# A change to a kernel

A Trainium2 kernel in raw Bass. Each change is traced through the code before it is run; then its result is given, and at the end why.

## The inputs

The reference program's inputs, by name, type and shape:

~~~text
x: float32 [8192, 128]
adj: float32 [8192, 8192]
L0_gnn_N: float32 [8192, 128]
L0_gnn_W_in: float32 [128, 128]
L0_gnn_b_in: float32 [128]
L0_gnn_g1: float32 [256]
L0_gnn_be1: float32 [256]
L0_gnn_W1: float32 [512, 256]
L0_gnn_b1: float32 [512]
L0_gnn_g2: float32 [512]
L0_gnn_be2: float32 [512]
L0_gnn_W2: float32 [128, 512]
L0_gnn_b2: float32 [128]
L1_gnn_weight: float32 [128, 128]
L1_gnn_bias: float32 [128]
~~~

## The kernel

This version passes the check below. Parts that the changes do not touch are left out, as marked.

~~~python
from contextlib import ExitStack
import concourse.bass as bass
from concourse import mybir
F32 = mybir.dt.float32
F32R = mybir.dt.float32r
ALU = mybir.AluOpType
ACT = mybir.ActivationFunctionType
P = 128
D = 128
NODES = 8192
H = 512
EPS = 1e-5
SLOPE = 0.01
BANK = 512
GROUP = 2048
GROUPS = NODES // GROUP
BANKS = GROUP // BANK
TILES = NODES // P
CHUNK = BANK // P
CHUNKS = NODES // BANK
RING = 4
TURNS = TILES // RING
KT = 2 * D // P
QT = H // P
HALF = GROUP // 2
HALVES = 2
PAIRS = 4
SPLIT = (1,)
NT_PIECE = 4
SCRATCH = 1024
def gnn_kernel(nc, adjT, x_rows, n_rows, nT, w_inT, b_in, g1, be1, w1T, b1, g2, be2, w2T, b2,
               weight, bias, out_rows):
    with ExitStack() as ctx:
        top = [-(-nc.sbuf_base // 64) * 64]
        def at(name, shape, dt=F32, offset=None):
            size = 4
            for n in shape[1:]:
                size *= n
            if offset is None:
                offset = top[0]
                top[0] += -(-size // 32) * 32
            return nc.alloc_sbuf_tensor_at(name, shape, dt, offset=offset)
        ring = at("ring", [P, RING, GROUP])
# ... lines 44 to 51 left out
        nTs = hid[:, :, 1, :]
        degacc = [hid[:, 4 * b:4 * b + 4, 2, :] for b in range(2)]
# ... lines 54 to 56 left out
        def x1_chunk(c):
            return hid[:, bass.ds(c, 1), 2, :].squeeze(1)
        def x1_tile(c, i):
            return hid[:, bass.ds(c, 1), 2, i * D:(i + 1) * D].squeeze(1)
        def x_tile(c, i):
            return hid[:, bass.ds(c, 1), 3, i * D:(i + 1) * D].squeeze(1)
        def ring_half(s, h):
            return ring[:, s, h * HALF:(h + 1) * HALF].rearrange("p (a b) -> p a b", b=BANK)
# ... lines 65 to 75 left out
        n_parts = at("n_parts", [P, 2, 2, BANK], F32R, offset=work + 20 * BANK)
# ... lines 77 to 85 left out
        g1_s = at("g1_s", [P, KT])
        be1_s = at("be1_s", [P, KT])
# ... lines 88 to 114 left out
        acc = ctx.enter_context(nc.psum_tensor("acc", [P, BANKS, BANK], F32))
        ps = [ctx.enter_context(nc.psum_tensor(f"ps{i}", [P, BANK], F32)) for i in range(4)]
        def sem(name):
            return ctx.enter_context(nc.semaphore(name))
        win_in, w_in_l, xn_in, stored = (
            sem(n) for n in ("win_in", "w_in_l", "xn_in", "stored"))
        x_in = [sem(f"x_in{i}") for i in range(4)]
        nT_in = [sem(f"nT_in{i}") for i in range(CHUNKS // NT_PIECE)]
        xn_first = [sem(f"xn_first{c}") for c in range(4)]
        adj_in = [sem(f"adj_in{s}") for s in range(RING)]
        const_ok, ident_ok = sem("const_ok"), sem("ident_ok")
        ln_part, ln_var, ln_rstd, ln_shift = sem("ln_part"), sem("ln_var"), sem("ln_rstd"), sem("ln_shift")
        rows_norm, rows_turned, turned_kept, mh_made, mh_kept = (
            sem(n) for n in ("rows_norm", "rows_turned", "turned_kept", "mh_made", "mh_kept"))
        staged, tile_summed, deg_added = sem("staged"), sem("tile_summed"), sem("deg_added")
        hi_staged, lo_staged, hi_split, lo_split = (
            sem(n) for n in ("hi_staged", "lo_staged", "hi_split", "lo_split"))
        m2n_kept, deg_made, deg_kept, bn1_seen = (
            sem(n) for n in ("m2n_kept", "deg_made", "deg_kept", "bn1_seen"))
        xn_made = sem("xn_made")
        dve_step, pool_step = sem("dve_step"), sem("pool_step")
        m2n_hi_ok, m2n_lo_ok, w1_hi_ok, w1_lo_ok, n_hi_ok, n_lo_ok, n_used = (
            sem(n) for n in ("m2n_hi_ok", "m2n_lo_ok", "w1_hi_ok", "w1_lo_ok", "n_hi_ok",
                             "n_lo_ok", "n_used"))
        bn_var, bn_rstd, shift_ok, cvec_made, scaled_ok = (
            sem(n) for n in ("bn_var", "bn_rstd", "shift_ok", "cvec_made", "scaled_ok"))
        z_made, z_biased, h_kept, h_seen = sem("z_made"), sem("z_biased"), sem("h_kept"), sem("h_seen")
        y_made, y_biased, y_kept, y_turned, x1_made = sem("y_made"), sem("y_biased"), sem("y_kept"), sem("y_turned"), sem("x1_made")
        deg_final, d_ok = sem("deg_final"), sem("d_ok")
        ln2_var, ln2_rstd, ln2_shift = sem("ln2_var"), sem("ln2_rstd"), sem("ln2_shift")
        rows2_norm, rows2_turned, turned2_kept, sup_made, hi_kept, lo_kept = (
            sem(n) for n in ("rows2_norm", "rows2_turned", "turned2_kept", "sup_made", "hi_kept", "lo_kept"))
        bias_added = sem("bias_added")
        staged2, split_hi, split_lo, half_summed = (
            sem(n) for n in ("staged2", "split_hi", "split_lo", "half_summed"))
        sum_kept, sum_turned, out_made = sem("sum_kept"), sem("sum_turned"), sem("out_made")
        PASS = GROUPS * TILES
        x_pieces = ((0, 2), (2, 4), (4, 10), (10, CHUNKS))
        def cols(t, n=1):
            return bass.ds(t, n)
        block = ctx.enter_context(nc.Block())
        @block.sync
        def _(sp):
            xr_d = x_rows.rearrange("p (c j) -> p c j", j=BANK)
            def load_x(i):
                a, b = x_pieces[i]
                sp.dma_start(xr[:, a:b, :], xr_d[:, a:b, :]).then_inc(x_in[i], 16)
            def load_tile(tile, s):
                sp.dma_start(ring[:, s, :], adjT[tile]).then_inc(adj_in[s], 16)
            load_x(0)
            sp.dma_start(w_in_s[:, :], w_inT).then_inc(win_in, 16)
            sp.dma_start(b_in_s[:, :], b_in.partition_broadcast(P)).then_inc(win_in, 16)
            load_tile(0, 0)
            load_x(1)
            load_tile(1, 1)
            load_tile(2, 2)
            load_x(2)
            load_tile(3, 3)
            def next_turn(k):
                for s in range(RING):
                    sp.wait_ge(tile_summed, RING * (k - 1) + s + 1)
                    sp.wait_ge(deg_added, RING * (k - 1) + s + 1)
                    load_tile(RING * k + s, s)
            next_turn(1)
            load_x(3)
            with sp.Fori(2, TURNS // 2) as k:
                next_turn(k)
            sp.dma_start(w1_s[:, :, :], w1T.rearrange("(k p) h -> p k h", p=P)).then_inc(w_in_l, 16)
            sp.dma_start(w2_s[:, :, :], w2T.rearrange("(k p) h -> p k h", p=P)).then_inc(w_in_l, 16)
            sp.dma_start(w_s[:, :], weight).then_inc(w_in_l, 16)
            sp.dma_start(bias_s[:, :], bias.partition_broadcast(P)).then_inc(w_in_l, 16)
            for dst, src in ((g1_s, g1), (be1_s, be1), (b1_s, b1), (g2_s, g2), (be2_s, be2), (b2_s, b2)):
                sp.dma_start(dst[:, :], src).then_inc(w_in_l, 16)
            with sp.Fori(TURNS // 2, TURNS) as k:
                next_turn(k)
            for i, a in enumerate(range(0, CHUNKS, NT_PIECE)):
                next_turn(TURNS + 2 * i)
                sp.dma_start(nTs[:, a:a + NT_PIECE, :], nT.rearrange("p (c j) -> p c j", j=BANK)[
                    :, a:a + NT_PIECE, :]).then_inc(nT_in[i], 16)
                next_turn(TURNS + 2 * i + 1)
            with sp.Fori(TURNS + 2 * CHUNKS // NT_PIECE, PASS // RING) as k:
                next_turn(k)
            for s in range(RING):
                sp.wait_ge(tile_summed, PASS - RING + s + 1)
                sp.wait_ge(deg_added, PASS - RING + s + 1)
                load_tile(s, s)
            for c in range(4):
                sp.wait_ge(y_made, c + 1)
                sp.dma_start(x1_chunk(c), xr_d[:, c, :]).then_inc(xn_first[c], 16)
                sp.dma_start(hid[:, c, 3, :], n_rows.rearrange("p (c j) -> p c j", j=BANK)[:, c, :])\
                    .then_inc(xn_first[c], 16)
            with sp.Fori(1, PASS // RING) as k:
                for s in range(RING):
                    sp.wait_ge(split_lo, HALVES * (RING * (k - 1) + s + 1))
                    load_tile(RING * k + s, s)
            with sp.Fori(0, CHUNKS) as c:
                sp.wait_ge(out_made, c + 1)
                sp.dma_start(out_rows.rearrange("p (c j) -> p c j", j=BANK)[:, bass.ds(c, 1), :].squeeze(1),
                             x1_chunk(c)).then_inc(stored, 16)
            sp.wait_ge(stored, 16 * CHUNKS)
        @block.gpsimd
        def _(pool):
            pool.memset(ident[:, :], 0.0).then_inc(const_ok, 1)
            pool.memset(ones[:, :], 1.0).then_inc(const_ok, 1)
            pool.memset(mhalf[:, :], -0.5).then_inc(const_ok, 1)
            pool.wait_ge(const_ok, 3)
            pool.affine_select(out=ident[:, :], in_=ident[:, :], compare_op=ALU.not_equal, fill=1.0,
                               base=0, pattern=[[-1, P]], channel_multiplier=1).then_inc(ident_ok, 1)
            def row_scales(c, var, rstd, shift):
                at4 = cols(CHUNK * c, CHUNK)
                pool.wait_ge(var, c + 1)
                pool.tensor_tensor(ln_rs[:, at4], ln_ve[:, at4], mhalf[:, :], ALU.pow).then_inc(rstd, 1)
                pool.wait_ge(rstd, c + 1)
                pool.tensor_tensor(ln_sh[:, at4], ln_neg[:, at4], ln_rs[:, at4], ALU.mult).then_inc(shift, 1)
            with pool.Fori(0, CHUNKS) as c:
                row_scales(c, ln_var, ln_rstd, ln_shift)
            for k in range(KT):
                pool.wait_ge(bn_var, k + 1)
                pool.tensor_tensor(bn_rs[:, k:k + 1], bn_ve[:, k:k + 1], mhalf[:, 0:1], ALU.pow).then_inc(bn_rstd, 1)
            pool.wait_ge(deg_final, 1)
            with pool.Fori(0, CHUNKS) as c:
                at4 = cols(CHUNK * c, CHUNK)
                pool.tensor_tensor(dinv[:, at4], deg[:, at4], mhalf[:, :], ALU.pow).then_inc(pool_step, 1)
            pool.wait_ge(bn_var, KT + 1)
            pool.tensor_tensor(bn_rs[:, :], bn_ve[:, :], mhalf[:, 0:QT], ALU.pow).then_inc(bn_rstd, 1)
            def add_rows(c):
                if isinstance(c, int) and c < 4:
                    pool.wait_ge(xn_first[c], 32)
                else:
                    pool.wait_ge(xn_in, 32 * (c - 3))
                pool.tensor_tensor(x1_chunk(c), x1_chunk(c), hid[:, cols(c), 3, :].squeeze(1),
                                   ALU.add).then_inc(xn_made, 1)
            add_rows(0)
            add_rows(1)
# ... lines 249 to 255 left out
            row_scales(CHUNKS - 1, ln2_var, ln2_rstd, ln2_shift)
            pool.wait_ge(rows2_norm, CHUNKS * CHUNK)
            with pool.Fori(0, CHUNKS) as c:
                for i in range(CHUNK):
                    pool.tensor_tensor(x1_tile(c, i), x1_tile(c, i), bias_s[:, :], ALU.add).then_inc(bias_added, 1)
        @block.scalar
        def _(act):
            def normalise(c, rows, shift, done, turned, tiles=CHUNK):
                act.wait_ge(shift, c + 1)
                if turned is not None:
                    act.wait_ge(turned, c)
                for i in range(CHUNK):
                    t = CHUNK * c + i
                    act.activation(hn[:, i, :], rows(c, i), ACT.Relu, bias=ln_sh[:, cols(t)],
                                   scale=ln_rs[:, cols(t)]).then_inc(done, 1)
            def mh_tile(t, s):
                return hid[:, cols(t), 0, s * D:(s + 1) * D].squeeze(1)
            def feed_tile(g, k, s, first=False):
                tile = TILES * g + RING * k + s
                if not first:
                    act.wait_ge(tile_summed, tile - RING + 1)
                if s not in SPLIT:
                    act.activation(stage[:, s, :], mh_tile(k, s), ACT.Copy).then_inc(staged, 1)
                    return
                act.activation(stage_hi[:, s, :], mh_tile(k, s), ACT.Copy).then_inc(hi_staged, 1)
                act.wait_ge(adj_in[s], 16 * (TURNS * g + k + 1))
                for h in range(HALVES):
                    act.activation(first_halves[h][0], ring_half(s, h), ACT.Copy).then_inc(hi_split, 1)
            def first_turn(k, first=False, ahead=True):
                act.wait_ge(mh_kept, k + 1)
                for s in range(RING):
                    feed_tile(0, k, s, first)
                    if s == 2 and ahead:
                        normalise(k + 2, x_tile, ln_shift, rows_norm, rows_turned)
            def keep_group(g):
                act.wait_ge(tile_summed, TILES * (g + 1))
                for j in range(BANKS):
                    act.activation(m2nT[:, bass.ds(GROUP * g + BANK * j, BANK)], acc[:, j, :],
                                   ACT.Copy).then_inc(m2n_kept, 1)
            normalise(0, x_tile, ln_shift, rows_norm, None)
# ... lines 296 to 302 left out
            def split_m2n(c):
                act.wait_ge(m2n_kept, c + 1)
                act.activation(parts[:, c, 3, :], m2nT[:, c * BANK:(c + 1) * BANK], ACT.Copy)\
                    .then_inc(m2n_hi_ok, 1)
            def split_w1(k):
                act.wait_ge(shift_ok, k + 1)
                act.activation(w1_parts[k][:, 0, :], w1_s[:, k, :], ACT.Copy,
                               scale=bn_s[:, k:k + 1]).then_inc(w1_hi_ok, 1)
            def split_n(c, b):
                if not isinstance(c, int) or c >= 2:
                    act.wait_ge(n_used, c - 1)
                act.activation(n_parts[:, b, 0, :], nTs[:, cols(c), :].squeeze(1), ACT.Copy).then_inc(n_hi_ok, 1)
            for g in range(1, GROUPS):
                feed_tile(g, 0, 0)
# ... lines 317 to 334 left out
            def keep_z(c):
                for q in range(QT):
                    act.wait_ge(z_made, QT * c + q + 1)
                    act.activation(hid[:, cols(c), q, :].squeeze(1), ps[q][:, :], ACT.Identity,
                                   bias=c1[:, q:q + 1]).then_inc(z_biased, 1)
# ... lines 340 to 344 left out
            keep_z(CHUNKS - 1)
            def keep_y(c, first=False):
                act.wait_ge(y_made, c + 1)
                if not first:
                    act.wait_ge(y_turned, c)
                act.activation(yT[:, :], ps[2][:, :], ACT.Identity, bias=c2[:, 0:1]).then_inc(y_biased, 1)
                if isinstance(c, int) and c < 4:
                    return
                act.wait_ge(xn_made, c)
                act.dma_start(x1_chunk(c), x_rows.rearrange("p (c j) -> p c j", j=BANK)[
                    :, cols(c), :].squeeze(1)).then_inc(xn_in, 16)
                act.dma_start(hid[:, cols(c), 3, :].squeeze(1), n_rows.rearrange("p (c j) -> p c j", j=BANK)[
                    :, cols(c), :].squeeze(1)).then_inc(xn_in, 16)
            def keep_hi(c):
                act.wait_ge(sup_made, c + 1)
                for i in range(CHUNK):
                    act.activation(parts[:, cols(c), 0, i * D:(i + 1) * D].squeeze(1),
                                   ps[3][:, i * D:(i + 1) * D], ACT.Copy,
                                   scale=dsc[:, cols(CHUNK * c + i)]).then_inc(hi_kept, 1)
            act.wait_ge(scaled_ok, 2)
            keep_y(0, first=True)
# ... lines 366 to 372 left out
            normalise(2, x1_tile, ln2_shift, rows2_norm, rows2_turned)
            def split_tile(g, k, s, first=False):
                tile = TILES * g + RING * k + s
                if not first:
                    act.wait_ge(half_summed, HALVES * (tile - RING + 1))
                for n, to in enumerate((stage_hi, stage_lo)):
                    act.activation(to[:, s, :], parts[:, cols(k), n, s * D:(s + 1) * D].squeeze(1).bitcast(F32),
                                   ACT.Copy).then_inc(staged2, 1)
                act.wait_ge(adj_in[s], 16 * (TURNS * (GROUPS + g) + k + 1))
                for h in range(HALVES):
                    pair = HALVES * (s % 2) + h
                    if not (first and s < 2):
                        act.wait_ge(half_summed, HALVES * tile + h - PAIRS + 1)
                    act.activation(halves[:, pair, 0], ring_half(s, h), ACT.Copy).then_inc(split_hi, 1)
            def made_turn(k, first=False, y=True, norm=True, support=True):
                act.wait_ge(lo_kept, CHUNK * (k + 1))
                split_tile(0, k, 0, first)
                if support:
                    keep_hi(k + 1)
                split_tile(0, k, 1, first)
                split_tile(0, k, 2, first)
                split_tile(0, k, 3, first)
                if y:
                    keep_y(k + 4)
                if norm:
                    normalise(k + 3, x1_tile, ln2_shift, rows2_norm, rows2_turned)
# ... lines 399 to 405 left out
            def keep_sums(g):
                act.wait_ge(half_summed, HALVES * TILES * (g + 1))
                for j in range(BANKS):
                    if g:
                        act.wait_ge(sum_turned, BANKS * (g - 1) + j + 1)
                    act.activation(sumT[:, j, :], acc[:, j, :], ACT.Copy).then_inc(sum_kept, 1)
# ... lines 412 to 421 left out
        def _(dve):
            steps = [0]
            def step(ins):
                steps[0] += 1
                ins.then_inc(dve_step, 1)
                dve.wait_ge(dve_step, steps[0])
            def plain():
                dve.wait_ge(const_ok, 3)
            def carry():
                dve.tensor_copy(tick[:, :], ones[:, :])
            def row_stats(c, rows, part, var, first=False):
                plain()
                for i in range(CHUNK):
                    last = dve.bn_stats(ln_bn[:, i, :], rows(c, i))
                last.then_inc(part, 1)
                dve.wait_ge(part, 3 * c + 1)
                carry()
                for i in range(CHUNK):
                    last = dve.bn_aggr(ln_mv[:, i, :], ln_bn[:, i, :])
                last.then_inc(part, 1)
                dve.wait_ge(part, 3 * c + 2)
                at4 = cols(CHUNK * c, CHUNK)
                dve.tensor_scalar(ln_neg[:, at4], ln_mv[:, :, 0], -1.0, None, ALU.mult).then_inc(part, 1)
                dve.tensor_scalar(ln_ve[:, at4], ln_mv[:, :, 1], EPS, None, ALU.add).then_inc(var, 1)
                dve.wait_ge(part, 3 * c + 3)
                dve.wait_ge(var, c + 1)
            def keep_turned(c):
                dve.wait_ge(rows_turned, c + 1)
                if not isinstance(c, int) or c:
                    dve.wait_ge(mh_made, c)
                dve.tensor_copy(hT[:, :], ps[0][:, :]).then_inc(turned_kept, 1)
            def keep_mh(c):
                dve.wait_ge(mh_made, c + 1)
                dve.tensor_tensor(hid[:, cols(c), 0, :].squeeze(1).rearrange("p (i d) -> p i d", d=D),
                                  ps[1][:, :].rearrange("p (i d) -> p i d", d=D),
                                  b_in_s[:, :].unsqueeze(1).broadcast_to([P, CHUNK, D]),
                                  ALU.add).then_inc(mh_kept, 1)
            def add_tile(g, k, s):
                tile, sums = TILES * g + RING * k + s, degacc[g % 2]
                dve.wait_ge(adj_in[s], 16 * (TURNS * g + k + 1))
                if isinstance(k, int) and k == 0 and s == 0:
                    if g >= 2:
                        dve.wait_ge(deg_made, g - 1)
                    dve.tensor_copy(sums, ring[:, s, :].rearrange("p (a b) -> p a b", b=BANK)).then_inc(deg_added, 1)
                else:
                    if s in SPLIT:
                        dve.wait_ge(hi_staged, TURNS * g + k + 1)
                        dve.tensor_tensor(stage_lo1[:, s, :], hid[:, cols(k), 0, s * D:(s + 1) * D].squeeze(1),
                                          stage_hi[:, s, :].bitcast(F32), ALU.subtract).then_inc(lo_staged, 1)
                        for h in range(HALVES):
                            dve.wait_ge(hi_split, HALVES * (TURNS * g + k) + h + 1)
                            dve.tensor_tensor(first_halves[h][1], ring_half(s, h),
                                              first_halves[h][0].bitcast(F32), ALU.subtract).then_inc(lo_split, 1)
                    dve.wait_ge(deg_added, tile)
                    dve.tensor_tensor(sums, sums, ring[:, s, :].rearrange("p (a b) -> p a b", b=BANK),
                                      ALU.add).then_inc(deg_added, 1)
            dve.wait_ge(x_in[0], 16)
            row_stats(0, x_tile, ln_part, ln_var)
            row_stats(1, x_tile, ln_part, ln_var)
            dve.wait_ge(win_in, 32)
            keep_turned(0)
            keep_mh(0)
            dve.wait_ge(x_in[1], 16)
            row_stats(2, x_tile, ln_part, ln_var)
            def first_turn(k, make=True, stats=True):
                if make:
                    keep_turned(k + 1)
                for s in range(RING):
                    add_tile(0, k, s)
                    if s == 1 and make:
                        keep_mh(k + 1)
                if stats:
                    row_stats(k + 3, x_tile, ln_part, ln_var)
            def keep_degrees(g):
                dve.wait_ge(deg_made, g + 1)
                dve.tensor_copy(deg[:, bass.ds(GROUP // P * g, GROUP // P)],
                                ps[2][:, 0:GROUP // P]).then_inc(deg_kept, 1)
            def m2n_stats(c):
                dve.wait_ge(m2n_kept, c + 1)
                dve.bn_stats(bn1_st[:, 1, c, :], m2nT[:, c * BANK:(c + 1) * BANK]).then_inc(bn1_seen, 1)
            def nT_stats(c):
                dve.bn_stats(bn1_st[:, 0, c, :], nTs[:, c, :]).then_inc(bn1_seen, 1)
            first_turn(0)
            dve.wait_ge(x_in[2], 16)
            with dve.Fori(1, x_pieces[3][0] - 3) as k:
                first_turn(k)
            dve.wait_ge(x_in[3], 16)
            with dve.Fori(x_pieces[3][0] - 3, CHUNKS - 3) as k:
                first_turn(k)
            first_turn(CHUNKS - 3, stats=False)
            first_turn(CHUNKS - 2, stats=False)
            first_turn(CHUNKS - 1, make=False, stats=False)
            def rest_of_m2n(c):
                dve.wait_ge(m2n_hi_ok, c + 1)
                dve.wait_ge(bn1_seen, (0 if c < BANKS else CHUNKS) + c + 1)
                dve.tensor_tensor(m2n_lo[:, c * BANK:(c + 1) * BANK], m2nT[:, c * BANK:(c + 1) * BANK],
                                  parts[:, c, 3, :].bitcast(F32), ALU.subtract).then_inc(m2n_lo_ok, 1)
            def rest_of_n(c, b):
                dve.wait_ge(n_hi_ok, c + 1)
                dve.tensor_tensor(n_parts[:, b, 1, :], nTs[:, cols(c), :].squeeze(1),
                                  n_parts[:, b, 0, :].bitcast(F32), ALU.subtract).then_inc(n_lo_ok, 1)
            def bn_moments(st, k, count):
                step(dve.bn_aggr(bn_mv[:, k, :], st[:, k, :, :].rearrange("p c s -> p (c s)")))
                dve.tensor_scalar(bn_ve[:, k:k + 1], bn_mv[:, k, 1:2], EPS, None, ALU.add).then_inc(count, 1)
            def bn_shift(k, gamma, beta, rstd):
                dve.wait_ge(bn_rstd, rstd)
                step(dve.tensor_tensor(bn_s[:, k], bn_rs[:, k], gamma[:, k], ALU.mult))
                step(dve.tensor_tensor(bn_ms[:, k], bn_mv[:, k, 0], bn_s[:, k], ALU.mult))
                dve.tensor_tensor(bn_t[:, k], beta[:, k], bn_ms[:, k], ALU.subtract).then_inc(shift_ok, 1)
            def rest_of_w1(k):
                dve.wait_ge(w1_hi_ok, k + 1)
                dve.scalar_tensor_tensor(out=w1_parts[k][:, 1, :], in0=w1_s[:, k, :], scalar=bn_s[:, k:k + 1],
                                         in1=w1_parts[k][:, 0, :].bitcast(F32), op0=ALU.mult,
                                         op1=ALU.subtract).then_inc(w1_lo_ok, 1)
            for g in range(1, GROUPS):
                for s in range(RING):
# ... lines 538 to 543 left out
                for k in range(2, 3 + CHUNKS // 2):
                    for s in range(RING):
                        add_tile(g, k, s)
                        if k == 2:
                            rest_of_m2n(BANKS * (g - 1) + s)
                        elif g == 1 and s % 2:
                            c = 2 * (k - 3) + s // 2
                            if c % NT_PIECE == 0:
                                dve.wait_ge(nT_in[c // NT_PIECE], 16)
                            nT_stats(c)
                if g == 2:
                    dve.wait_ge(w_in_l, 16 * 10)
                    dve.wait_ge(bn1_seen, CHUNKS + BANKS * 2)
                    bn_moments(bn1_st, 0, bn_var)
                    bn_shift(slice(0, 1), g1_s, be1_s, 1)
                with dve.Fori(3 + CHUNKS // 2, TURNS) as k:
                    for s in range(RING):
                        add_tile(g, k, s)
                if g == 2:
                    rest_of_w1(0)
            for c in range(2):
                rest_of_n(c, c)
            keep_degrees(GROUPS - 1)
            for j in range(BANKS):
                m2n_stats(BANKS * (GROUPS - 1) + j)
            dve.wait_ge(bn1_seen, 2 * CHUNKS)
            bn_moments(bn1_st, 1, bn_var)
            bn_shift(slice(1, 2), g1_s, be1_s, 2)
            rest_of_w1(1)
            dve.wait_ge(cvec_made, 1)
            dve.tensor_tensor(c1[:, :], acc[:, 0, 0:QT], b1_s[:, :], ALU.add).then_inc(scaled_ok, 1)
            for j in range(BANKS):
                rest_of_m2n(BANKS * (GROUPS - 1) + j)
            dve.wait_ge(deg_kept, GROUPS)
            step(dve.tensor_scalar(dzero[:, :], deg[:, :], 0.0, None, ALU.is_equal))
            dve.tensor_tensor(deg[:, :], deg[:, :], dzero[:, :], ALU.add).then_inc(deg_final, 1)
            def leaky(u):
                return dve.scalar_tensor_tensor(out=u, in0=u, scalar=SLOPE, in1=u, op0=ALU.mult, op1=ALU.max)
            def keep_h(c):
                for q in range(QT + 1):
                    if q < QT:
                        dve.wait_ge(z_biased, QT * c + q + 1)
                        leaky(hid[:, cols(c), q, :].squeeze(1)).then_inc(h_kept, 1)
                    if q:
                        plain()
                        dve.wait_ge(h_kept, QT * c + q)
                        dve.bn_stats(bn2_st[:, q - 1, cols(c), :].squeeze(1),
                                     hid[:, cols(c), q - 1, :].squeeze(1)).then_inc(h_seen, 1)
            with dve.Fori(0, CHUNKS - 3, 2) as c:
                for b in range(2):
                    keep_h(c + b)
                    rest_of_n(c + b + 2, b)
            keep_h(CHUNKS - 2)
            keep_h(CHUNKS - 1)
            dve.wait_ge(h_seen, CHUNKS * QT)
            for k in range(QT):
                last = dve.bn_aggr(bn_mv[:, k, :], bn2_st[:, k, :, :].rearrange("p c s -> p (c s)"))
            step(last)
            dve.tensor_scalar(bn_ve[:, :], bn_mv[:, :, 1], EPS, None, ALU.add).then_inc(bn_var, 1)
            bn_shift(slice(0, QT), g2_s, be2_s, KT + 1)
            dve.wait_ge(cvec_made, 2)
            step(dve.tensor_tensor(c2[:, :], acc[:, 0, 0:1], b2_s[:, :], ALU.add))
            for q in range(QT):
                last = dve.tensor_scalar(w2_s[:, q, :], w2_s[:, q, :], bn_s[:, q:q + 1], None, ALU.mult)
            last.then_inc(scaled_ok, 1)
            def leave_y(c):
                dve.wait_ge(y_biased, c + 1)
                leaky(yT[:, :]).then_inc(y_kept, 1)
            def make_x1(c):
                dve.wait_ge(xn_made, c + 1)
                dve.wait_ge(y_turned, c + 1)
                dve.tensor_tensor(x1_chunk(c), x1_chunk(c), ps[0][:, :], ALU.add).then_inc(x1_made, 1)
                plain()
                dve.wait_ge(x1_made, c + 1)
# ... lines 618 to 627 left out
                dve.tensor_scalar(ln_neg[:, at4], ln_mv[:, :, 0], -1.0, None, ALU.mult).then_inc(ln_part, 1)
                dve.tensor_scalar(ln_ve[:, at4], ln_mv[:, :, 1], EPS, None, ALU.add).then_inc(ln2_var, 1)
                dve.wait_ge(ln_part, 3 * (CHUNKS + c) + 3)
                dve.wait_ge(ln2_var, c + 1)
            def keep_turned2(c):
                dve.wait_ge(rows2_turned, c + 1)
                if not isinstance(c, int) or c:
                    dve.wait_ge(sup_made, c)
                dve.tensor_copy(hT[:, :], ps[1][:, :]).then_inc(turned2_kept, 1)
            def keep_lo(c):
                dve.wait_ge(hi_kept, CHUNK * (c + 1))
                for i in range(CHUNK):
                    dve.scalar_tensor_tensor(
                        out=parts[:, cols(c), 1, i * D:(i + 1) * D].squeeze(1),
                        in0=ps[3][:, i * D:(i + 1) * D], scalar=dsc[:, cols(CHUNK * c + i)],
                        in1=parts[:, cols(c), 0, i * D:(i + 1) * D].squeeze(1).bitcast(F32),
                        op0=ALU.mult, op1=ALU.subtract).then_inc(lo_kept, 1)
            leave_y(0)
            dve.wait_ge(pool_step, CHUNKS)
            step(dve.tensor_tensor(dzero[:, :], dinv[:, :], dzero[:, :], ALU.mult))
            dve.tensor_tensor(dsc[:, :], dinv[:, :], dzero[:, :], ALU.subtract).then_inc(d_ok, 1)
            dve.wait_ge(d_ok, 1)
            make_x1(0)
# ... lines 651 to 658 left out
            def rest_of_tile(g, k, s):
                tile = TILES * g + RING * k + s
                for h in range(HALVES):
                    pair = HALVES * (s % 2) + h
                    dve.wait_ge(split_hi, HALVES * tile + h + 1)
                    dve.tensor_tensor(halves[:, pair, 1], ring_half(s, h),
                                      halves[:, pair, 0].bitcast(F32), ALU.subtract).then_inc(split_lo, 1)
            def made_turn(k, y=True, x1=True, turned=True, support=True):
                rest_of_tile(0, k, 0)
# ... lines 668 to 678 left out
            def finish_chunk(c, j):
                dve.wait_ge(sum_turned, c + 1)
                for i in range(CHUNK):
                    last = dve.scalar_tensor_tensor(
                        out=x1_tile(c, i), in0=ps[j][:, i * D:(i + 1) * D], scalar=dsc[:, cols(CHUNK * c + i)],
                        in1=x1_tile(c, i), op0=ALU.mult, op1=ALU.add)
                last.then_inc(out_made, 1)
# ... lines 686 to 691 left out
            for g in range(1, GROUPS):
                rest_of_tile(g, 0, 0)
                rest_of_tile(g, 0, 1)
                if g == 1:
                    dve.wait_ge(bias_added, TILES)
                for s in range(RING):
                    rest_of_tile(g, (s + 2) // RING, (s + 2) % RING)
# ... lines 699 to 707 left out
        def _(pe):
            def turn_rows(c, kept, norm, to, done):
                pe.wait_ge(norm, CHUNK * (c + 1))
                if not isinstance(c, int) or c:
                    pe.wait_ge(kept, c)
                for i in range(CHUNK):
                    last = pe.transpose(to[:, i * D:(i + 1) * D], hn[:, i, :], ident[:, :])
                last.then_inc(done, 1)
            def make_mh(c):
                pe.wait_ge(turned_kept, c + 1)
                if not isinstance(c, int) or c:
                    pe.wait_ge(mh_kept, c)
                for i in range(CHUNK):
                    last = pe.matmul(ps[1][:, i * D:(i + 1) * D], hT[:, i * D:(i + 1) * D], w_in_s[:, :],
                                     start=True, stop=True)
                last.then_inc(mh_made, 1)
            def sum_tile(g, k, s, start=False, stop=False):
                tile, turn = TILES * g + RING * k + s, TURNS * g + k
                pe.wait_ge(adj_in[s], 16 * (turn + 1))
                if s in SPLIT:
                    pe.wait_ge(hi_staged, turn + 1)
                    pe.wait_ge(lo_staged, turn + 1)
                    for h, (hi, lo) in enumerate(first_halves):
                        pe.wait_ge(hi_split, HALVES * turn + h + 1)
                        for n, (w, a) in enumerate(((stage_hi, hi), (stage_lo1, hi), (stage_hi, lo))):
                            if n == 2:
                                pe.wait_ge(lo_split, HALVES * turn + h + 1)
                            for j in range(2):
                                last = pe.matmul(acc[:, 2 * h + j, :], w[:, s, :], a[:, j, :],
                                                 start=False, stop=False)
                    last.then_inc(tile_summed, 1)
                    return
                pe.wait_ge(staged, (RING - len(SPLIT)) * turn + s + 1 - sum(x < s for x in SPLIT))
                for j in range(BANKS):
                    if start and g:
                        pe.wait_ge(m2n_kept, BANKS * (g - 1) + j + 1)
                    last = pe.matmul(acc[:, j, :], stage[:, s, :], ring[:, s, j * BANK:(j + 1) * BANK],
                                     start=start, stop=stop)
                last.then_inc(tile_summed, 1)
            pe.wait_ge(ident_ok, 1)
            turn_rows(0, turned_kept, rows_norm, ps[0], rows_turned)
            pe.wait_ge(win_in, 32)
            make_mh(0)
            def first_turn(k, make=True, first=False, end=False):
                if make:
                    turn_rows(k + 1, turned_kept, rows_norm, ps[0], rows_turned)
                for s in range(RING):
                    sum_tile(0, k, s, start=first and s == 0, stop=end and s == RING - 1)
                    if s == 1 and make:
                        make_mh(k + 1)
            def make_degrees(g):
                pe.wait_ge(deg_added, TILES * (g + 1))
                if g:
                    pe.wait_ge(deg_kept, g)
                for i in range(GROUP // P):
                    last = pe.matmul(ps[2][:, i:i + 1],
                                     degacc[g % 2][:, i // CHUNK, i % CHUNK * P:(i % CHUNK + 1) * P],
                                     ones[:, :], start=True, stop=True)
                last.then_inc(deg_made, 1)
            first_turn(0, first=True)
            with pe.Fori(1, TURNS - 1) as k:
                first_turn(k)
            first_turn(TURNS - 1, make=False, end=True)
# ... lines 771 to 781 left out
            def add_z(c, q, k, hi, lo):
                w_hi, w_lo = (w1_parts[k][:, n, q * P:(q + 1) * P] for n in range(2))
                pe.matmul(ps[q][:, :], w_hi, hi, start=k == 0, stop=False)
                pe.matmul(ps[q][:, :], w_lo, hi, start=False, stop=False)
                return pe.matmul(ps[q][:, :], w_hi, lo, start=False, stop=k == KT - 1)
            def z_of_n(c, b, first=False):
                pe.wait_ge(n_lo_ok, c + 1)
                for q in range(QT):
                    if not first:
                        pe.wait_ge(z_biased, QT * (c - 1) + q + 1)
                    last = add_z(c, q, 0, n_parts[:, b, 0, :], n_parts[:, b, 1, :])
                last.then_inc(n_used, 1)
            def z_of_m2n(c):
                pe.wait_ge(m2n_lo_ok, c + 1)
                for q in range(QT):
                    add_z(c, q, 1, parts[:, cols(c), 3, :].squeeze(1),
                          m2n_lo[:, bass.ds(BANK * c, BANK)]).then_inc(z_made, 1)
            pe.wait_ge(w1_lo_ok, 1)
            pe.wait_ge(deg_kept, GROUPS)
            z_of_n(0, 0, first=True)
            pe.wait_ge(m2n_kept, CHUNKS)
# ... lines 803 to 820 left out
            pe.wait_ge(scaled_ok, 2)
            def make_y(c, first=False):
                if not first:
                    pe.wait_ge(y_biased, c)
                for q in range(QT):
                    last = pe.matmul(ps[2][:, :], w2_s[:, q, :], hid[:, cols(c), q, :].squeeze(1),
                                     start=q == 0, stop=q == QT - 1)
                last.then_inc(y_made, 1)
            def turn_y(c):
                pe.wait_ge(y_kept, c + 1)
                if not isinstance(c, int) or c:
                    pe.wait_ge(x1_made, c)
                for i in range(CHUNK):
                    last = pe.transpose(ps[0][:, i * D:(i + 1) * D], yT[:, i * P:(i + 1) * P], ident[:, :])
                last.then_inc(y_turned, 1)
            def make_support(c):
                pe.wait_ge(turned2_kept, c + 1)
                if not isinstance(c, int) or c:
                    pe.wait_ge(lo_kept, CHUNK * c)
                for i in range(CHUNK):
                    last = pe.matmul(ps[3][:, i * D:(i + 1) * D], hT[:, i * D:(i + 1) * D], w_s[:, :],
                                     start=True, stop=True)
                last.then_inc(sup_made, 1)
            def turn_rows2(c):
                turn_rows(c, turned2_kept, rows2_norm, ps[1], rows2_turned)
# ... lines 846 to 858 left out
            def sum_tile2(g, k, s, start=False, stop=False):
                tile = TILES * g + RING * k + s
                pe.wait_ge(staged2, 2 * tile + 2)
                for h in range(HALVES):
                    hi, lo = (halves[:, HALVES * (s % 2) + h, n] for n in range(2))
                    pe.wait_ge(split_hi, HALVES * tile + h + 1)
                    for n, (w, a) in enumerate(((stage_hi, hi), (stage_lo, hi), (stage_hi, lo))):
                        if n == 2:
                            pe.wait_ge(split_lo, HALVES * tile + h + 1)
                        for j in range(2):
                            if start and n == 0 and g:
# ... lines 870 to 873 left out
            def turn_sums(c, j):
                pe.wait_ge(sum_kept, c + 1)
                if c >= BANKS:
                    pe.wait_ge(out_made, c - BANKS + 1)
                for i in range(CHUNK):
                    last = pe.transpose(ps[j][:, i * D:(i + 1) * D], sumT[:, j, i * P:(i + 1) * P], ident[:, :])
                last.then_inc(sum_turned, 1)
# ... lines 881 to 911 left out
def kernel(x, adj, L0_gnn_N, L0_gnn_W_in, L0_gnn_b_in, L0_gnn_g1, L0_gnn_be1, L0_gnn_W1, L0_gnn_b1,
# ... lines 913 to 916 left out
    def rows(a):
        return np.ascontiguousarray(np.asarray(a).reshape(TILES, P, D).transpose(1, 0, 2).reshape(P, NODES))
    def columns(a):
        return np.ascontiguousarray(np.asarray(a).reshape(-1, P).T)
# ... lines 921 to 933 left out
    args = [nc.dram_tensor(name, a.shape, F32, kind="ExternalInput").ap() for name, a in arrays.items()]
    out_rows = nc.dram_tensor("out_rows", (P, NODES), F32, kind="ExternalOutput").ap()
# ... lines 936 to 940 left out
~~~

## The check

Each version is built for the chip and then run in the instruction-level simulator with its race detector on. The run must end, and the outputs must be finite and agree with the reference within bounds. A version can fail by a data race, a semaphore race, a deadlock, NaN or inf, wrong values, a read of memory that it has not written, or a refusal by the build. The simulator fills memory that was never written with NaN and refuses most reads of bytes that still belong to an earlier tile.

## Change 1, to the kernel above

~~~diff
--- before.py
+++ after.py
@@ -25,7 +25,8 @@
 HALF = GROUP // 2
 HALVES = 2
 PAIRS = 4
-SPLIT = (1,)
+SPLIT = (1, 3)
+SUMS = 3
 NT_PIECE = 4
 SCRATCH = 1024
 def gnn_kernel(nc, adjT, x_rows, n_rows, nT, w_inT, b_in, g1, be1, w1T, b1, g2, be2, w2T, b2,
@@ -129,6 +130,7 @@
         staged, tile_summed, deg_added = sem("staged"), sem("tile_summed"), sem("deg_added")
         hi_staged, lo_staged, hi_split, lo_split = (
             sem(n) for n in ("hi_staged", "lo_staged", "hi_split", "lo_split"))
+        first_half_used, deg_added_p = sem("first_half_used"), sem("deg_added_p")
         m2n_kept, deg_made, deg_kept, bn1_seen = (
             sem(n) for n in ("m2n_kept", "deg_made", "deg_kept", "bn1_seen"))
         xn_made = sem("xn_made")
@@ -150,6 +152,10 @@
         sum_kept, sum_turned, out_made = sem("sum_kept"), sem("sum_turned"), sem("out_made")
         PASS = GROUPS * TILES
         x_pieces = ((0, 2), (2, 4), (4, 10), (10, CHUNKS))
+        def split_tiles(turn, s):
+            return len(SPLIT) * turn + sum(x < s for x in SPLIT)
+        def ring_banks(s):
+            return ring[:, s, :].rearrange("p (a b) -> p a b", b=BANK)
         def cols(t, n=1):
             return bass.ds(t, n)
         block = ctx.enter_context(nc.Block())
@@ -174,6 +180,7 @@
                 for s in range(RING):
                     sp.wait_ge(tile_summed, RING * (k - 1) + s + 1)
                     sp.wait_ge(deg_added, RING * (k - 1) + s + 1)
+                    sp.wait_ge(deg_added_p, RING * (k - 1) + s + 1)
                     load_tile(RING * k + s, s)
             next_turn(1)
             load_x(3)
@@ -197,6 +204,7 @@
             for s in range(RING):
                 sp.wait_ge(tile_summed, PASS - RING + s + 1)
                 sp.wait_ge(deg_added, PASS - RING + s + 1)
+                sp.wait_ge(deg_added_p, PASS - RING + s + 1)
                 load_tile(s, s)
             for c in range(4):
                 sp.wait_ge(y_made, c + 1)
@@ -226,15 +234,56 @@
                 pool.tensor_tensor(ln_rs[:, at4], ln_ve[:, at4], mhalf[:, :], ALU.pow).then_inc(rstd, 1)
                 pool.wait_ge(rstd, c + 1)
                 pool.tensor_tensor(ln_sh[:, at4], ln_neg[:, at4], ln_rs[:, at4], ALU.mult).then_inc(shift, 1)
-            with pool.Fori(0, CHUNKS) as c:
-                row_scales(c, ln_var, ln_rstd, ln_shift)
-            for k in range(KT):
+            def add_tile(g, k, s):
+                turn, sums = TURNS * g + k, degacc[g % 2][:, SUMS:, :]
+                pool.wait_ge(adj_in[s], 16 * (turn + 1))
+                if isinstance(k, int) and k == 0 and s == 0:
+                    if g >= 2:
+                        pool.wait_ge(deg_made, g - 1)
+                    pool.tensor_copy(sums, ring_banks(s)[:, SUMS:, :]).then_inc(deg_added_p, 1)
+                else:
+                    pool.wait_ge(deg_added_p, RING * turn + s)
+                    pool.tensor_tensor(sums, sums, ring_banks(s)[:, SUMS:, :], ALU.add).then_inc(deg_added_p, 1)
+            def add_turn(g, k):
+                for s in range(RING):
+                    add_tile(g, k, s)
+            def bn1_rstd(k):
                 pool.wait_ge(bn_var, k + 1)
                 pool.tensor_tensor(bn_rs[:, k:k + 1], bn_ve[:, k:k + 1], mhalf[:, 0:1], ALU.pow).then_inc(bn_rstd, 1)
-            pool.wait_ge(deg_final, 1)
-            with pool.Fori(0, CHUNKS) as c:
+            def rest_of_n(c, b):
+                pool.wait_ge(n_hi_ok, c + 1)
+                pool.tensor_tensor(n_parts[:, b, 1, :], nTs[:, cols(c), :].squeeze(1),
+                                   n_parts[:, b, 0, :].bitcast(F32), ALU.subtract).then_inc(n_lo_ok, 1)
+            def degree_powers(c):
                 at4 = cols(CHUNK * c, CHUNK)
                 pool.tensor_tensor(dinv[:, at4], deg[:, at4], mhalf[:, :], ALU.pow).then_inc(pool_step, 1)
+            row_scales(0, ln_var, ln_rstd, ln_shift)
+            row_scales(1, ln_var, ln_rstd, ln_shift)
+            row_scales(2, ln_var, ln_rstd, ln_shift)
+            add_turn(0, 0)
+            with pool.Fori(1, TURNS - 2) as k:
+                row_scales(k + 2, ln_var, ln_rstd, ln_shift)
+                add_turn(0, k)
+            add_turn(0, TURNS - 2)
+            add_turn(0, TURNS - 1)
+            for g in range(1, GROUPS):
+                add_turn(g, 0)
+                with pool.Fori(1, 3 + CHUNKS // 2) as k:
+                    add_turn(g, k)
+                if g == 2:
+                    bn1_rstd(0)
+                with pool.Fori(3 + CHUNKS // 2, TURNS) as k:
+                    add_turn(g, k)
+            for c in range(2):
+                rest_of_n(c, c)
+            bn1_rstd(1)
+            pool.wait_ge(deg_final, 1)
+            with pool.Fori(0, CHUNKS - 3, 2) as c:
+                for b in range(2):
+                    rest_of_n(c + b + 2, b)
+                    degree_powers(c + b)
+            degree_powers(CHUNKS - 2)
+            degree_powers(CHUNKS - 1)
             pool.wait_ge(bn_var, KT + 1)
             pool.tensor_tensor(bn_rs[:, :], bn_ve[:, :], mhalf[:, 0:QT], ALU.pow).then_inc(bn_rstd, 1)
             def add_rows(c):
@@ -280,6 +329,10 @@
                 act.activation(stage_hi[:, s, :], mh_tile(k, s), ACT.Copy).then_inc(hi_staged, 1)
                 act.wait_ge(adj_in[s], 16 * (TURNS * g + k + 1))
                 for h in range(HALVES):
+                    if h == 0 and not (first and s == SPLIT[0]):
+                        act.wait_ge(first_half_used, split_tiles(TURNS * g + k, s))
+                    elif h and not (first and s == SPLIT[0]):
+                        act.wait_ge(tile_summed, tile - RING // len(SPLIT) + 1)
                     act.activation(first_halves[h][0], ring_half(s, h), ACT.Copy).then_inc(hi_split, 1)
             def first_turn(k, first=False, ahead=True):
                 act.wait_ge(mh_kept, k + 1)
@@ -457,24 +510,24 @@
                                   b_in_s[:, :].unsqueeze(1).broadcast_to([P, CHUNK, D]),
                                   ALU.add).then_inc(mh_kept, 1)
             def add_tile(g, k, s):
-                tile, sums = TILES * g + RING * k + s, degacc[g % 2]
+                tile, sums = TILES * g + RING * k + s, degacc[g % 2][:, :SUMS, :]
                 dve.wait_ge(adj_in[s], 16 * (TURNS * g + k + 1))
                 if isinstance(k, int) and k == 0 and s == 0:
                     if g >= 2:
                         dve.wait_ge(deg_made, g - 1)
-                    dve.tensor_copy(sums, ring[:, s, :].rearrange("p (a b) -> p a b", b=BANK)).then_inc(deg_added, 1)
+                    dve.tensor_copy(sums, ring_banks(s)[:, :SUMS, :]).then_inc(deg_added, 1)
                 else:
                     if s in SPLIT:
-                        dve.wait_ge(hi_staged, TURNS * g + k + 1)
+                        n_split = split_tiles(TURNS * g + k, s)
+                        dve.wait_ge(hi_staged, n_split + 1)
                         dve.tensor_tensor(stage_lo1[:, s, :], hid[:, cols(k), 0, s * D:(s + 1) * D].squeeze(1),
                                           stage_hi[:, s, :].bitcast(F32), ALU.subtract).then_inc(lo_staged, 1)
                         for h in range(HALVES):
-                            dve.wait_ge(hi_split, HALVES * (TURNS * g + k) + h + 1)
+                            dve.wait_ge(hi_split, HALVES * n_split + h + 1)
                             dve.tensor_tensor(first_halves[h][1], ring_half(s, h),
                                               first_halves[h][0].bitcast(F32), ALU.subtract).then_inc(lo_split, 1)
                     dve.wait_ge(deg_added, tile)
-                    dve.tensor_tensor(sums, sums, ring[:, s, :].rearrange("p (a b) -> p a b", b=BANK),
-                                      ALU.add).then_inc(deg_added, 1)
+                    dve.tensor_tensor(sums, sums, ring_banks(s)[:, :SUMS, :], ALU.add).then_inc(deg_added, 1)
             dve.wait_ge(x_in[0], 16)
             row_stats(0, x_tile, ln_part, ln_var)
             row_stats(1, x_tile, ln_part, ln_var)
@@ -516,10 +569,6 @@
                 dve.wait_ge(bn1_seen, (0 if c < BANKS else CHUNKS) + c + 1)
                 dve.tensor_tensor(m2n_lo[:, c * BANK:(c + 1) * BANK], m2nT[:, c * BANK:(c + 1) * BANK],
                                   parts[:, c, 3, :].bitcast(F32), ALU.subtract).then_inc(m2n_lo_ok, 1)
-            def rest_of_n(c, b):
-                dve.wait_ge(n_hi_ok, c + 1)
-                dve.tensor_tensor(n_parts[:, b, 1, :], nTs[:, cols(c), :].squeeze(1),
-                                  n_parts[:, b, 0, :].bitcast(F32), ALU.subtract).then_inc(n_lo_ok, 1)
             def bn_moments(st, k, count):
                 step(dve.bn_aggr(bn_mv[:, k, :], st[:, k, :, :].rearrange("p c s -> p (c s)")))
                 dve.tensor_scalar(bn_ve[:, k:k + 1], bn_mv[:, k, 1:2], EPS, None, ALU.add).then_inc(count, 1)
@@ -555,14 +604,15 @@
                     dve.wait_ge(w_in_l, 16 * 10)
                     dve.wait_ge(bn1_seen, CHUNKS + BANKS * 2)
                     bn_moments(bn1_st, 0, bn_var)
-                    bn_shift(slice(0, 1), g1_s, be1_s, 1)
-                with dve.Fori(3 + CHUNKS // 2, TURNS) as k:
+                with dve.Fori(3 + CHUNKS // 2, TURNS - 1) as k:
                     for s in range(RING):
                         add_tile(g, k, s)
                 if g == 2:
+                    bn_shift(slice(0, 1), g1_s, be1_s, 1)
+                for s in range(RING):
+                    add_tile(g, TURNS - 1, s)
+                if g == 2:
                     rest_of_w1(0)
-            for c in range(2):
-                rest_of_n(c, c)
             keep_degrees(GROUPS - 1)
             for j in range(BANKS):
                 m2n_stats(BANKS * (GROUPS - 1) + j)
@@ -592,7 +642,6 @@
             with dve.Fori(0, CHUNKS - 3, 2) as c:
                 for b in range(2):
                     keep_h(c + b)
-                    rest_of_n(c + b + 2, b)
             keep_h(CHUNKS - 2)
             keep_h(CHUNKS - 1)
             dve.wait_ge(h_seen, CHUNKS * QT)
@@ -725,17 +774,18 @@
                 tile, turn = TILES * g + RING * k + s, TURNS * g + k
                 pe.wait_ge(adj_in[s], 16 * (turn + 1))
                 if s in SPLIT:
-                    pe.wait_ge(hi_staged, turn + 1)
-                    pe.wait_ge(lo_staged, turn + 1)
+                    n_split = split_tiles(turn, s)
+                    pe.wait_ge(hi_staged, n_split + 1)
+                    pe.wait_ge(lo_staged, n_split + 1)
                     for h, (hi, lo) in enumerate(first_halves):
-                        pe.wait_ge(hi_split, HALVES * turn + h + 1)
+                        pe.wait_ge(hi_split, HALVES * n_split + h + 1)
                         for n, (w, a) in enumerate(((stage_hi, hi), (stage_lo1, hi), (stage_hi, lo))):
                             if n == 2:
-                                pe.wait_ge(lo_split, HALVES * turn + h + 1)
+                                pe.wait_ge(lo_split, HALVES * n_split + h + 1)
                             for j in range(2):
                                 last = pe.matmul(acc[:, 2 * h + j, :], w[:, s, :], a[:, j, :],
-                                                 start=False, stop=False)
-                    last.then_inc(tile_summed, 1)
+                                                 start=False, stop=stop and n == 2)
+                        last.then_inc(tile_summed if h else first_half_used, 1)
                     return
                 pe.wait_ge(staged, (RING - len(SPLIT)) * turn + s + 1 - sum(x < s for x in SPLIT))
                 for j in range(BANKS):
@@ -757,6 +807,7 @@
                         make_mh(k + 1)
             def make_degrees(g):
                 pe.wait_ge(deg_added, TILES * (g + 1))
+                pe.wait_ge(deg_added_p, TILES * (g + 1))
                 if g:
                     pe.wait_ge(deg_kept, g)
                 for i in range(GROUP // P):
~~~

### Trace

1. Hunks in diff order.
 - `SPLIT = (1, 3)`, `SUMS = 3`: ring slot 3 joins the split slots.
 - Semaphores `first_half_used`, `deg_added_p` are added, with helpers `split_tiles` and `ring_banks`.
 - sync: two reload loops also wait on `deg_added_p`.
 - gpsimd: gains `add_tile` on bank 3 of `degacc`, `rest_of_n`, and interleaved `row_scales`, `bn1_rstd`, `degree_powers`.
 - scalar: two waits before writes to `first_halves`.
 - vector: `add_tile` covers banks 0 to 2; indices use `n_split`; `rest_of_n` goes; `bn_shift` for k=0 moves behind turn 14 of g=2.
 - tensor: `n_split` indices, `stop` on split tiles, per-half increments, one wait in `make_degrees`.

2. Constants: TILES=64, TURNS=16, CHUNKS=16, GROUPS=4, BANKS=4, KT=2. The added semaphores carry the total from roughly eighty to two more, below the 256 on the core, of which some are reserved.

3. Do the `staged` counts still match? ACT increments `staged` for s=0 and s=2 only. PE waits `(RING - len(SPLIT)) * turn + s + 1 - sum(...)`: s=0 gives 2·turn+1, s=2 gives 2·turn+2. Turn 0 gives 1, 2; turn 7 gives 15, 16; turn 63 gives 127, 128. They match.

4. Split counts: `split_tiles(turn, s)` is 2·turn for s=1 and 2·turn+1 for s=3. `hi_staged` and `lo_staged` rise once per split tile; `hi_split` and `lo_split` twice. Turn 0: s=1 waits `hi_split` 1, 2; s=3 waits 3, 4. Turn 63, s=3: n_split=127, waits 255, 256, the totals. No wait asks for more than is produced.

5. Both split tiles share `first_halves`. Can ACT overwrite hi while PE or DVE still reads it? For h=0 ACT waits `first_half_used` at `split_tiles(...)`. At tile 3 that is 1, reached after tile 1's last h=0 matmul. PE had waited on `lo_split` before that matmul, so the DVE read is finished too. For h=1 ACT waits `tile_summed` at `tile - 2 + 1`: tile 3 waits 2 (tiles 0 and 1 done), tile 5 waits 4 (tiles 0 to 3), tile 255 waits 254 (through 253). The previous split tile is always tile−2. DVE writes the lo half only after `hi_split`, hence behind the same wait. `not (first and s == SPLIT[0])` skips only tile 1, which has no predecessor. Both halves are guarded.

6. `stage_lo1[:, 3, :]` and `stage_hi[:, 3, :]` are newly used slots in the first pass. ACT waits `tile_summed` at tile−3 before reusing `stage_hi`, and DVE writes `stage_lo1` after `hi_staged`, so reuse is ordered. The allocation of `stage_lo1` is among the omitted lines; its extent and aliases cannot be checked.

7. PE accumulation: `start` is used only with s=0, still unsplit. `stop=stop and n == 2` reaches all four banks through h and j. `last.then_inc(tile_summed if h else first_half_used, 1)` sits inside the h loop, so each tile raises `tile_summed` exactly once. The Trainium skill's PSUM page says `last_mm` has no observable hardware effect, and the first matmul's `first_mm` is unchanged.

8. Does ACT, waiting in tile 3 for tile 1, form a cycle in first_turn(k)? PE at tile 1 needs DVE's three subtractions, which need ACT's tile 1 work, already issued. `normalise(k + 2)` at s=2 needs `ln_shift` k+3, from Pool's `row_scales(k+2)`, which precedes `add_turn(0, k)`. That needs `row_stats(k+2)`, at the end of DVE turn k−1. Its last tile needs ACT's turn k−1 only. `rows_turned` k+2 comes from PE's `turn_rows(k+1)` before tile 0. No cycle follows.

9. Pool trips: row_scales 0, 1, 2 and turn 0; `Fori(1, 14)` gives scales 3 to 15 with turns 1 to 13; then turns 14 and 15. DVE makes statistics 0 to 2 before turn 0 and 3 to 15 at the ends of turns 0 to 12. `x_in[3]` follows `next_turn(1)`, which needs Pool turn 0 only. Sixteen scales, all reachable.

10. Pool sums: `degacc[g % 2][:, SUMS:, :]` is bank 3, DVE has 0 to 2, so writes are disjoint. Tile 64g copies; tile 64g+1 waits `deg_added_p` 64g+1, so each in-place add follows its predecessor's completion, as the GPSIMD page requires. For g=2 the copy waits `deg_made` 1, hence after PE read group 0. `make_degrees(g)` waits both semaphores at 64(g+1). All operands are SBUF, legal for Pool.

11. Ring reuse: `next_turn(k)` at slot s waits `deg_added_p` at 4(k−1)+s+1, exactly the Pool read of that slot. The pass change uses 256−4+s+1. In pass two Pool does not read the ring, so `split_lo` remains the guard.

12. bn1: Pool at g=2 finishes turns 0 to 10, then waits `bn_var` 1. DVE issues `bn_moments` after its own turn 10, with `bn1_seen` 24 from n statistics and groups 0 and 1. DVE goes on to turn 14 and then waits `bn_rstd` 1. Once past its turn 10, Pool needs nothing from DVE for `bn1_rstd(0)` beyond `bn_var`, so both move. `bn_shift` reads `bn_mv`, whose write was awaited by `step`.

13. Could the later `shift_ok` stall ACT? `split_w1(0)` waits `shift_ok` 1. If ACT issues it before feeding turns 11 to 14 of g=2, DVE would stand at `hi_staged` and both would stop. Its call lies in omitted lines. The DVE consumer `rest_of_w1(0)` is after turn 15, and `shift_ok` 1 comes before turn 15. Nothing printed shows an earlier call; this remains open.

14. A similar question: `feed_tile(g, 0, 3)` now waits `tile_summed` 64g+2, while PE's tile 64g waits `m2n_kept` from `keep_group(g-1)`. If ACT fed all four slots before keeping the group, that would be a cycle. The printed line is a lone `feed_tile(g, 0, 0)`, safe ahead of it; feeding (g,0,1) ahead needs only 64g and is safe too. The remaining order is omitted.

15. `rest_of_n` on Pool: it reads `nTs` and `n_parts[:, b, 0]` after `n_hi_ok` c+1. ACT read the same `nTs` chunk first, so the load precedes. Rewriting `n_parts[:, b, 1]` at c=2 follows `n_used` 1 through ACT's `split_n`. `keep_z(c)` overwrites `hid[:, c, 1, :]` only after `z_made`, behind PE's `n_lo_ok` wait, hence after Pool's read. Chunks 0, 1, then 2 to 15 from `Fori(0, 13, 2)`: sixteen increments. Removing DVE's copies removes only their `n_hi_ok` waits, which Pool now carries.

16. Pool waits `deg_final` before chunk 2. DVE reaches it through `cvec_made` 1 and `bn_rstd` 2; Pool has already issued chunks 0, 1 and `bn1_rstd(1)`. ACT's bias for z needs `scaled_ok`, also earlier than `deg_final`. No dependence on chunk 2 is shown. `degree_powers` covers 0 to 13, then 14, 15: `pool_step` reaches 16.

17. The riskiest new access is ACT's reuse of `first_halves`, closed by `act.wait_ge(first_half_used, split_tiles(TURNS * g + k, s))` and the `tile_summed` wait beside it. The printed lines close the counts and reuses that they show. The residue includes the extent of `stage_lo1` and the omitted ACT order of steps 13 and 14, where a deadlock would be the likeliest failure. The forecast is that the version passes.

Verdict before the run: it passes the check (chance of passing: 77 in 100).

### Result

The version passed the check.

## Why change 1 passed

A near version failed with a semaphore race:

~~~text
SemaphoreRace: PE (I-5632) increments semaphore 132:tile_summed from 1 to 2 and is not ordered after SP (I-116)'s wait for it >= 1, which can be met by PE (I-5612) (incremented it to 1) and also by this update: on hardware the wait may pass after either.
~~~

From that version to this one:

~~~diff
--- before.py
+++ after.py
@@ -131,5 +131,5 @@
         hi_staged, lo_staged, hi_split, lo_split = (
             sem(n) for n in ("hi_staged", "lo_staged", "hi_split", "lo_split"))
-        parts_used, deg_added_p = sem("parts_used"), sem("deg_added_p")
+        first_half_used, deg_added_p = sem("first_half_used"), sem("deg_added_p")
         m2n_kept, deg_made, deg_kept, bn1_seen = (
             sem(n) for n in ("m2n_kept", "deg_made", "deg_kept", "bn1_seen"))
@@ -330,6 +330,8 @@
                 act.wait_ge(adj_in[s], 16 * (TURNS * g + k + 1))
                 for h in range(HALVES):
-                    if not (first and s == SPLIT[0]):
-                        act.wait_ge(parts_used, HALVES * (split_tiles(TURNS * g + k, s) - 1) + h + 1)
+                    if h == 0 and not (first and s == SPLIT[0]):
+                        act.wait_ge(first_half_used, split_tiles(TURNS * g + k, s))
+                    elif h and not (first and s == SPLIT[0]):
+                        act.wait_ge(tile_summed, tile - RING // len(SPLIT) + 1)
                     act.activation(first_halves[h][0], ring_half(s, h), ACT.Copy).then_inc(hi_split, 1)
             def first_turn(k, first=False, ahead=True):
@@ -784,6 +786,5 @@
                                 last = pe.matmul(acc[:, 2 * h + j, :], w[:, s, :], a[:, j, :],
                                                  start=False, stop=stop and n == 2)
-                        last.then_inc(parts_used, 1)
-                    pe.nop().then_inc(tile_summed, 1)
+                        last.then_inc(tile_summed if h else first_half_used, 1)
                     return
                 pe.wait_ge(staged, (RING - len(SPLIT)) * turn + s + 1 - sum(x < s for x in SPLIT))
~~~

The easiest place to break is the count that releases ring slots. In `next_turn(1)` SP waits `tile_summed` at 1 before it reloads slot 0, so 1 must mean that tile 0's matmuls have completed. The code keeps this with `last.then_inc(tile_summed if h else first_half_used, 1)`: a split tile's increment rides on its own last matmul. The Trainium skill's PSUM and TensorE pages state the deciding rule. Engine-attached updates fire on completion and matmuls complete in program order, while an increment on a nop waits only for dispatch.

The near version ended a split tile with `pe.nop().then_inc(tile_summed, 1)`. The message names I-5632 raising the count from 1 to 2, against I-5612 raising it to 1. The message prints no opcodes, but in turn 0 `sum_tile` raises the count once per tile in order, so I-5612 is tile 0's last matmul and I-5632 is tile 1's nop. The nop could then be the increment that meets SP's wait while tile 0 is still being read from the ring.

Dropping `parts_used` also changed ACT's waits. Half 0 follows `first_half_used`, and half 1 follows `tile_summed` at `tile - RING // len(SPLIT) + 1`, which is 2 at tile 3. Both counts now come from matmuls, so reuse of `first_halves` stays ordered. Neither version was run on a chip.

The trace in hindsight. The forecast was right. Steps 5 and 7 decided it: reuse of `first_halves` and one `tile_summed` increment per tile. Neither says that the increment sits on a matmul, not a nop, the difference the near run exposes.

Step 8 is false in "needs ACT's turn k−1 only": the tile also waits `adj_in[3]` and `deg_added`. Step 9 is false in "needs Pool turn 0 only": `next_turn(1)` also waits `tile_summed` and `deg_added` up to 4. Step 14 is false in "needs only 64g": `feed_tile(g, 0, 1)` also waits `first_half_used` at 32g and `adj_in[1]`. Step 10 says "as the GPSIMD page requires": that page asks for a wait where a Pool instruction reads partitions that a different core wrote, and these adds start at the same partition, so each core reads back its own.

Steps 6, 13, 14 and 16 rest on left-out lines, and step 7 does for `start` in later groups. The pass settles the deadlock doubts of 13 and 14 for the simulator.

To carry over. When a TensorE tile is split into several matmul groups, check that each semaphore increment that frees its inputs is attached to the last matmul reading them, to a later matmul or to a drain, and not to a trailing nop with no wait or drain before it, which signals only dispatch.
